# A change to a kernel

A Trainium2 kernel in raw Bass. Each change is traced through the code before it is run; then its result is given, and at the end why.

## The inputs

The reference program's inputs, by name, type and shape:

~~~text
x: float32 [32, 64, 128]
ctx_512: float32 [32, 64, 64]
L0_attn_Wq: float32 [128, 128]
L0_attn_Wk: float32 [128, 128]
L0_attn_Wv: float32 [128, 128]
L0_attn_Wo: float32 [128, 128]
L0_xattn_Wq: float32 [128, 128]
L0_xattn_bq: float32 [128]
L0_xattn_Wk: float32 [64, 128]
L0_xattn_bk: float32 [128]
L0_xattn_Wv: float32 [64, 128]
L0_xattn_bv: float32 [128]
L0_ffn_norm1_w: float32 [128]
L0_ffn_Wq: float32 [128, 128]
L0_ffn_Wk: float32 [128, 32]
L0_ffn_Wv: float32 [128, 32]
L0_ffn_Wo: float32 [128, 128]
L0_ffn_norm2_w: float32 [128]
L0_ffn_router_w: float32 [128, 8]
L0_ffn_router_b: float32 [8]
L0_ffn_W1: float32 [8, 128, 512]
L0_ffn_b1: float32 [8, 512]
L0_ffn_W2: float32 [8, 128, 512]
L0_ffn_b2: float32 [8, 512]
L0_ffn_W3: float32 [8, 512, 128]
L0_ffn_b3: float32 [8, 128]
~~~

## The kernel

This version passes the check below. Parts that the changes do not touch are left out, as marked.

~~~python
import concourse.bass as bass
from concourse import mybir
from contextlib import ExitStack
P = 128
NB, S, D = 32, 64, 128
T = NB * S // P
H, DH = 16, 8
G4, J4 = 4, 4
SLOT = P // J4
PAIRS = H // 2
VW = DH + 1
GR = 4
NG = T // GR
CD = 64
E, F, FC = 8, 512, 4
# ... lines 16 to 24 stand in the diff
ALU = mybir.AluOpType
ACT = mybir.ActivationFunctionType
X = mybir.AxisListType.X
def program(nc, a, out):
    ctx = ExitStack()
    with ctx:
        def sb(name, shape, dt=fp32):
            return ctx.enter_context(nc.sbuf_tensor(name, shape, dt))
        def sem(name):
            return ctx.enter_context(nc.semaphore(name))
        bank = [ctx.enter_context(nc.psum_tensor(f"bank{i}", [P, 512], fp32)) for i in range(8)]
        x_rows = nc.dram_tensor("x_rows", [(E + 1) * REGION, XW], fp32, kind="Internal").ap()
        y_rows = nc.dram_tensor("y_rows", [2 * ROWS, D], fp32, kind="Internal").ap()
        x_in = sb("x_in", [P, T, D])
        x_res = sb("x_res", [P, T, D])
        xT = sb("xT", [P, T * P])
# ... lines 41 to 55 left out
        w1 = sb("w1", [P, E, F])
        w2 = sb("w2", [P, E, F])
        w3 = sb("w3", [P, E, FC, D])
        rw = sb("rw", [P, E])
# ... lines 60 to 69 stand in the diff
        causal_q = sb("causal_q", [P, P], f16)
        causal_k = sb("causal_k", [P, J4, S], f16)
        rope = sb("rope", [P, 3, D // 2])
        rope_e = sb("rope_e", [P, 2, D // 2])
        rope_o = sb("rope_o", [P, 2, D // 2])
        before = sb("before", [P, P])
        ones = sb("ones", [P, P])
        expert_m8 = sb("expert_m8", [P, E])
# ... lines 78 to 84 stand in the diff
        out_row = sb("out_row", [P, T, 2])
        q_nat = sb("q_nat", [P, 2, H, SLOT])
        squares = sb("squares", [P, 2, D])
# ... lines 88 to 90 left out
        k_diag = sb("k_diag", [P, 2, G4, J4, S])
        v_diag = sb("v_diag", [P, T, PAIRS, 2, 2, VW])
        row_max = sb("row_max", [P, 2, 8])
        probs = sb("probs", [P, H, S])
# ... lines 95 to 101 left out
        s_xw = sem("xattn_weights_loaded"); s_mw = sem("moe_weights_loaded")
        s_prep = sem("zeros_set"); s_wprep = sem("weights_prepared"); s_link = sem("dve_link")
        s_plink = sem("pool_link")
        s_bi = sem("biases_loaded"); s_bp = sem("bias_parts_ready"); s_b3 = sem("bias_rows_ready")
# ... lines 106 to 108 left out
        links = {s_plink: 1}
        def link(eng, ins, sm):
            links[sm] = links.get(sm, 0) + 1
            ins.then_inc(sm, 1)
# ... lines 113 to 119 stand in the diff
                  (wkv_g[:, 1, :], a["L0_ffn_Wv"]), (wo[1][:], a["L0_ffn_Wo"])]
        def row(name):
            return a[name].rearrange("(o d) -> o d", o=1)
        def col(name):
            return a[name].rearrange("(d o) -> d o", o=1)
        with nc.Block() as block:
            @block.sync
            def _(sp):
                for dst, src in ATTN_W:
                    sp.dma_start(dst, src).then_inc(s_aw, 16)
                sp.dma_start(xT[:], a["xT"]).then_inc(s_x, 16)
                sp.dma_start(x_in[:], view(a["x"])).then_inc(s_x, 16)
                sp.dma_start(ctxT[:], a["ctxT"]).then_inc(s_ctx, 16)
                for dst, src in [(xwq[:], a["L0_xattn_Wq"]), (xwk[:], a["L0_xattn_Wk"]), (xwv[:], a["L0_xattn_Wv"]),
                                 (xbq[:], col("L0_xattn_bq")), (xbk[:], col("L0_xattn_bk")),
                                 (xbv[:], row("L0_xattn_bv").broadcast_to([P, D])),
                                 (n1w[:], row("L0_ffn_norm1_w").broadcast_to([P, D])),
                                 (n2w[:], row("L0_ffn_norm2_w").broadcast_to([P, D])),
                                 (rb[:], row("L0_ffn_router_b").broadcast_to([P, E])),
                                 (rw[:], a["L0_ffn_router_w"])]:
                    sp.dma_start(dst, src).then_inc(s_xw, 16)
# ... lines 141 to 149 stand in the diff
                    act.dma_start(dst[:], a[name]).then_inc(s_const, 16)
            @block.gpsimd
# ... lines 152 to 157 stand in the diff
                nc.vector.memset(q_nat[:], 0.0).then_inc(s_prep, 1)
                dve.wait_ge(s_aw, 16 * len(ATTN_W))
                w = wqk[0][:].rearrange("p a (h d) -> p (a h) d", d=DH)
                link(dve, nc.vector.tensor_reduce(wmean[:], w, X, ALU.add), s_link)
                link(dve, nc.vector.tensor_scalar(wmean[:], wmean[:], 1.0 / DH, None, ALU.mult), s_link)
                link(dve, nc.vector.tensor_tensor(w, w, wmean[:].unsqueeze(2).broadcast_to([P, 32, DH]), ALU.subtract), s_link)
                nc.vector.tensor_scalar(wqk[0][:, 1, :], wqk[0][:, 1, :], 1.0 / DH, None, ALU.mult)
                for dst, k, f in ((wqk[1][:, 1, :], 0, float(DH) ** -0.5), (wv[1][:], 1, 1.0)):
                    src = wkv_g[:, k, :].rearrange("p (g d) -> p g d", d=DH).unsqueeze(2).broadcast_to([P, G4, J4, DH])
                    last = nc.vector.tensor_scalar(dst.rearrange("p (g j d) -> p g j d", g=G4, j=J4), src, f, None, ALU.mult)
                last.then_inc(s_wprep, 1)
                dve.wait_ge(s_plink, 1)
# ... lines 170 to 172 left out
        def attention(k, x_src):
# ... lines 174 to 178 left out
            s_bt = sem(nm + "qkT_ready")
# ... lines 180 to 192 left out
            s_oc = sem(nm + "oT_copied")
# ... lines 194 to 197 left out
            W = P // 2
# ... lines 199 to 206 left out
            def pe_transpose_qk(pe, t, first=False):
# ... lines 208 to 218 left out
                last.then_inc(s_bt, 1)
            def pe_scores(pe, t, u):
                pe.wait_ge(s_qT, t + 1)
                pe.wait_ge(s_kd, t + 1)
                for half in range(2):
                    for g2 in range(2):
                        g = 2 * half + g2
                        dst = bank[4 + half][:, g2 * 256:(g2 + 1) * 256]
# ... lines 227 to 248 left out
            def pe_transpose_o(pe, t, qT_count):
                pe.wait_ge(s_on, t + 1)
                pe.wait_ge(s_qT, qT_count)
                nc.tensor.transpose(bank[2][:, 0:P], o_nat[:].rearrange("p h d -> p (h d)"), ident[:]).then_inc(s_ot, 1)
            def pe_out(pe, t):
                pe.wait_ge(s_oc, t + 1)
                nc.tensor.matmul(bank[3][:, 0:D], oT[:], wo[k][:], start=True, stop=True).then_inc(s_wo, 1)
            def act_slots(act, t):
# ... lines 257 to 263 left out
                for h2 in range(2):
                    src = bank[0][h2 * W:(h2 + 1) * W, 2 * D:4 * D].rearrange("p (b q h d) -> p b q h d", b=2, q=PAIRS, h=2)
# ... lines 266 to 269 left out
            def act_qT(act, t, u):
                act.wait_ge(s_bt, t + 1)
                nc.scalar.activation(qT[:, u].rearrange("p g q -> p (g q)"), bank[2][:], ACT.Copy).then_inc(s_qT, 1)
# ... lines 273 to 276 left out
            def act_probsT(act, t, half):
                act.wait_ge(s_pt, 2 * t + half + 1)
                nc.scalar.activation(probsT[:, 4 * half:4 * half + 4, :].rearrange("p h s -> p (h s)"), bank[6 + half][:],
                                     ACT.Copy).then_inc(s_ps, 1)
            def act_oT(act, t):
                act.wait_ge(s_ot, t + 1)
                nc.scalar.activation(oT[:], bank[2][:, 0:P], ACT.Copy).then_inc(s_oc, 1)
            def dve_softmax(dve, t):
                for half in range(2):
# ... lines 286 to 289 left out
                    nc.vector.tensor_tensor(probs[:, 8 * half:8 * half + 8, :], sc,
                                            row_max[:, half, :].unsqueeze(2).broadcast_to([P, 8, S]),
                                            ALU.subtract).then_inc(s_sh, 1)
            def dve_kT(dve, t, u):
                dve.wait_ge(s_bt, t + 1)
                nc.vector.tensor_reduce(kT[:, u], bank[1][:].rearrange("p (g b s) -> p g s b", g=G4, b=2), X,
                                        ALU.add).then_inc(s_kT, 1)
            def dve_var(dve, t):
# ... lines 298 to 300 left out
                nc.vector.tensor_reduce(var[:], squares[:].rearrange("p a (h d) -> p (a h) d", d=DH), X,
                                        ALU.add).then_inc(s_vr, 1)
                dve.wait_ge(s_vr, t + 1)
                nc.vector.tensor_tensor(q_nat[:, :, :, 2 * DH:2 * DH + 2].rearrange("p a h b -> p (a h) b"),
                                        var[:].unsqueeze(2).broadcast_to([P, 2 * H, 2]), vmask[:],
                                        ALU.mult).then_inc(s_var, 1)
# ... lines 307 to 321 left out
            def dve_residual(dve, t):
                dve.wait_ge(s_wo, t + 1)
                nc.vector.tensor_tensor(r_tile[:], bank[3][:, 0:D], x_src[:, t, :], ALU.add).then_inc(s_rs, 1)
# ... lines 325 to 329 left out
            def pool_xT(pool, t, buf, need):
# ... lines 331 to 333 left out
                src = xT[:, bass.ds(t * P, P)].rearrange("p (b s) -> p b s", b=2).unsqueeze(2).broadcast_to([P, 2, 2, S])
                nc.gpsimd.tensor_copy(xT_tile[:, buf], src).then_inc(s_xt, 1)
            def pool_diag(pool, t, u):
                pool.wait_ge(s_kT, t + 1)
                pool.nop(nofuse=True)
                src = kT[:, u].unsqueeze(2).broadcast_to([P, G4, J4, S])
# ... lines 340 to 342 left out
            def pe_step(pe, n, u, prev=True, nxt2=True, nxt3=True):
                pe_scores(pe, n, u)
                if prev:
                    pe_pv(pe, n - 1, prev != "first")
                if nxt2:
                    pe_transpose_qk(pe, n + 2)
                if nxt3:
                    pe_project(pe, n + 3, 1 - u)
                if prev:
                    pe_transpose_o(pe, n - 1, n + 3 if nxt2 else T)
                pe_transpose_probs(pe, n)
                if prev:
                    pe_out(pe, n - 1)
# ... lines 356 to 470 left out
        def cross_attention():
# ... lines 472 to 504 left out
            with nc.Block() as block:
# ... lines 506 to 559 left out
                def _(act):
                    act.wait_ge(s_z, 1)
                    for part, g in order:
                        b = g % 2
                        if part == "H":
# ... lines 565 to 567 left out
                            nc.scalar.activation(xaT[b][:], bank[0][:], ACT.Copy).then_inc(s_hc, 1)
                            act.wait_ge(s_q, g + 1)
                            nc.scalar.activation(xq[b][:].rearrange("p i q -> p (i q)"), bank[1][:], ACT.Identity,
                                                 bias=xbq[:, 0:1]).then_inc(s_qc, 1)
# ... lines 572 to 576 left out
                        if part == "V":
                            act.wait_ge(s_t, g + 1)
                            nc.scalar.activation(xpT[:].rearrange("p i q -> p (i q)"), bank[5][:], ACT.Copy).then_inc(s_tc, 1)
                        if part == "R":
                            act.wait_ge(s_rt, g + 1)
                            nc.scalar.activation(xT[:, g * GR * P:(g + 1) * GR * P], bank[7][:], ACT.Copy).then_inc(s_rc, 1)
                @block.vector
                def _(dve):
                    nc.vector.memset(q_nat[:, :, :, 2 * DH:2 * DH + 2], 0.0)
                    dve_mean_var(dve, stats, mean[:], rstd[:], vscr[:], EPS_LN, s_link).then_inc(s_va, 1)
                    dve.wait_ge(s_rd, 1)
                    for part, g in order:
                        b = g % 2
                        tg = tiles(g)
                        if part == "H":
# ... lines 592 to 596 left out
                            nc.vector.tensor_tensor(xv[:, tg, :], bank[3][:].rearrange("p (i d) -> p i d", i=GR),
                                                    xbv[:].unsqueeze(1).broadcast_to([P, GR, D]), ALU.add).then_inc(s_v, 1)
# ... lines 599 to 608 left out
                        if part == "V":
# ... lines 610 to 622 left out
                            dve_mean_var(dve, stats[:, tg, :], mean2[:, tg], var2[:, tg], vscr[:, tg], EPS_LN,
                                         s_link).then_inc(s_gv, 1)
                        if part == "R":
# ... lines 626 to 633 left out
                            nc.vector.tensor_scalar(ms2[:, tg], ms2[:, tg], EPS_RMS, None, ALU.add).then_inc(s_ms, 1)
# ... lines 635 to 645 left out
                            for i in range(GR):
                                t = g * GR + i
                                last = nc.vector.tensor_scalar(xr[:, i, :], xr[:, i, :], rms2[:, t:t + 1], None, ALU.mult)
                            last.then_inc(s_xr, 1)
                @block.gpsimd
                def _(pool):
# ... lines 652 to 656 left out
                    w_eo = n1w[:].rearrange("p (d e) -> p e d", e=2)
                    pool.wait_ge(s_xw, 160)
                    nc.gpsimd.tensor_tensor(rope_e[:], rope[:, 0:2, :], w_eo[:, 0, :].unsqueeze(1).broadcast_to([P, 2, D // 2]), ALU.mult)
# ... lines 660 to 670 stand in the diff
                            tg = tiles(k)
                            pool.wait_ge(s_gv, k + 1)
                            nc.gpsimd.tensor_tensor(rstd2[:, tg], var2[:, tg], neg_half[:, tg], ALU.pow).then_inc(s_gr, 1)
                        if k >= 1:
                            g = k - 1
                            tg = tiles(g)
# ... lines 677 to 679 left out
                            odd = x_in[:, tg, :].rearrange("p i (d e) -> p i e d", e=2)[:, :, 1, :]
                            nc.gpsimd.tensor_tensor(rope_b[:], odd.unsqueeze(2).broadcast_to([P, GR, 2, D // 2]),
                                                    rope_o[:].unsqueeze(1).broadcast_to([P, GR, 2, D // 2]), ALU.mult).then_inc(s_ro, 1)
                            pool.wait_ge(s_ms, g + 1)
                            nc.gpsimd.tensor_tensor(rms2[:, tg], ms2[:, tg], neg_half[:, tg], ALU.pow).then_inc(s_rr, 1)
# ... lines 685 to 687 left out
        xs_rows = freed[:, 0:T * 2 * XW].rearrange("p (t c w) -> p t c w", t=T, c=2)
# ... lines 689 to 693 left out
        top = sb("top", [P, 2, GR]); pick = sb("pick", [P, 2, GR])
        chosen = sb("chosen", [P, 2, GR, E])
        both = sb("both", [P, T, E])
# ... lines 697 to 703 stand in the diff
        eb = sb("eb", [P, NBLK]); sbk = sb("sbk", [P, NBLK]); inside = sb("inside", [P, NBLK]); rowf = sb("rowf", [P, NBLK])
        expf = sb("expf", [P, NBLK]); padf = sb("padf", [P, E])
        row_tab = sb("row_tab", [P, NBLK], i32); exp_tab = sb("exp_tab", [P, NBLK], i32); pad_tab = sb("pad_tab", [P, E], i32)
# ... lines 707 to 709 left out
        def route():
# ... lines 711 to 717 left out
            s_ch = sem("r_choices_ready")
            s_gp = sem("r_gap_ready")
            s_ge = sem("r_gap_exp")
# ... lines 721 to 726 stand in the diff
                for e in experts:
                    first = eng.value_load(pad_tab[0:1, e:e + 1], min_val=0, max_val=E * REGION - P)
                    eng.dma_start(x_rows[bass.ds(first, P), :], pad_rows[:]).then_inc(s_pad, 16)
            with nc.Block() as block:
                @block.tensor
                def _(pe):
                    def transposes(g):
                        pe.wait_ge(s_xn, g + 1)
# ... lines 735 to 740 stand in the diff
                        for i in range(GR):
                            last = nc.tensor.matmul(bank[1][:, i * E:(i + 1) * E], xnT[:, i * P:(i + 1) * P], rw[:],
                                                    start=True, stop=True)
# ... lines 744 to 747 left out
                        dst = bank[2][:, 0:GR * E]
                        nc.tensor.matmul(dst, before[:], both[:, tiles(g), :].rearrange("p t e -> p (t e)"), start=True, stop=False)
                        nc.tensor.matmul(dst, ones[:], so_far[:, tiles(g), :].rearrange("p t e -> p (t e)"), start=False,
                                         stop=True).then_inc(s_ps, 1)
                    nc.tensor.matmul(bank[3][:, 0:E], ones[:], so_far[:, T, :], start=True, stop=True).then_inc(s_cn, 1)
                @block.scalar
                def _(act):
                    def copies(g):
# ... lines 756 to 761 stand in the diff
                            copies(g + 1)
                        act.wait_ge(s_gp, g + 1)
                        nc.scalar.activation(gap[:], gap[:], ACT.Exp).then_inc(s_ge, 1)
# ... lines 765 to 767 left out
                def _(pool):
                    pool.wait_ge(s_ms, 1)
                    nc.gpsimd.tensor_tensor(rms[:], rms[:], neg_half[:], ALU.pow).then_inc(s_rr, 1)
                    for g in range(NG):
                        pool.wait_ge(s_rc, g + 1)
                        pool.wait_ge(s_sl, g + 1)
                        for i in range(GR):
                            for c in range(2):
                                pool.indirect_dma_start(
                                    out=x_rows[:, :], out_offset=bass.IndirectOffsetOnAxis(ap=slot_ids[:, g, c, i:i + 1], axis=0),
                                    in_=xs_rows[:, g * GR + i, c, :], in_offset=None).then_inc(s_xs, 16)
# ... lines 779 to 787 stand in the diff
                @block.vector
                def _(dve):
                    TT, TR, TS = nc.vector.tensor_tensor, nc.vector.tensor_reduce, nc.vector.tensor_scalar
                    def lk(ins):
                        link(dve, ins, s_link)
                    nc.vector.memset(so_far[:, 0, :], 0.0)
                    nc.vector.tensor_copy(xs_rows[:, :, :, D], out_row[:])
                    iota = expert_m8[:].unsqueeze(1).broadcast_to([P, GR, E])
                    def over_e(ap):
                        return ap.unsqueeze(2).broadcast_to([P, GR, E])
                    def normed_rows(g):
                        for i in range(GR):
                            t = g * GR + i
                            last = nc.vector.scalar_tensor_tensor(out=xs_rows[:, t, 0, 0:D], in0=x_res[:, t, :],
# ... lines 802 to 809 left out
                    nc.vector.scalar_tensor_tensor(out=rms[:], in0=sq_means[:, :, 1], scalar=0.5, in1=rms[:],
                                                   op0=ALU.mult, op1=ALU.add).then_inc(s_ms, 1)
                    dve.wait_ge(s_rr, 1)
                    normed_rows(0)
                    for g in range(NG):
                        tg = tiles(g)
# ... lines 816 to 820 left out
                        for c, src in ((0, lg), (1, lg2)):
                            lk(TR(top[:, c, :], src[:], X, ALU.max))
                            lk(TT(hit[:], src[:], over_e(top[:, c, :]), ALU.is_equal))
                            lk(TT(hit[:], hit[:], iota, ALU.mult))
                            lk(TR(pick[:, c, :], hit[:], X, ALU.min))
                            lk(TT(chosen[:, c], iota, over_e(pick[:, c, :]), ALU.is_equal))
                            if c == 0:
                                lk(nc.vector.scalar_tensor_tensor(out=lg2[:], in0=chosen[:, 0], scalar=-3.0e38, in1=lg[:],
                                                                  op0=ALU.mult, op1=ALU.add))
                        TT(gap[:], top[:, 1, :], top[:, 0, :], ALU.subtract).then_inc(s_gp, 1)
                        lk(TT(both[:, tg, :], chosen[:, 0], chosen[:, 1], ALU.add))
                        for i in range(GR):
                            t = g * GR + i
                            last = TT(so_far[:, t + 1, :], so_far[:, t, :], both[:, t, :], ALU.add)
                            if i < GR - 1:
# ... lines 836 to 844 stand in the diff
                        lk(TT(pos2[:], chosen[:], pos[:].unsqueeze(1).broadcast_to([P, 2, GR, E]), ALU.mult))
                        lk(TR(slot[:], pos2[:], X, ALU.add))
                        nc.vector.tensor_copy(slot_ids[:, g], slot[:]).then_inc(s_sl, 1)
                    dve.wait_ge(s_cn, 1)
                    lk(nc.vector.tensor_copy(cnt[:], bank[3][:, 0:E]))
                    TT(padf[:], cnt[:], expert_row[:], ALU.add)
                    lk(TT(over[:], cnt[:].unsqueeze(2).broadcast_to([P, E, T]), blk128[:].unsqueeze(1).broadcast_to([P, E, T]),
                          ALU.is_gt))
                    nc.vector.tensor_copy(pad_tab[:], padf[:])
                    lk(TR(nblk[:], over[:], X, ALU.add))
                    lk(TT(trip[:], tri[:], nblk[:].unsqueeze(1).broadcast_to([P, E, E]), ALU.mult))
                    lk(TR(ends[:], trip[:], X, ALU.add))
                    lk(TT(past[:], blk_id[:].unsqueeze(2).broadcast_to([P, NBLK, E]),
                          ends[:].unsqueeze(1).broadcast_to([P, NBLK, E]), ALU.is_ge))
                    TR(eb[:], past[:], X, ALU.add)
                    lk(TT(past2[:], past[:], nblk[:].unsqueeze(1).broadcast_to([P, NBLK, E]), ALU.mult))
                    lk(TR(sbk[:], past2[:], X, ALU.add))
                    TS(inside[:], eb[:], float(E), None, ALU.is_lt)
                    TS(expf[:], eb[:], float(E - 1), None, ALU.min)
                    lk(TT(sbk[:], blk_id[:], sbk[:], ALU.subtract))
                    lk(TT(sbk[:], sbk[:], inside[:], ALU.mult))
                    lk(TS(sbk[:], sbk[:], float(P), None, ALU.mult))
                    lk(nc.vector.scalar_tensor_tensor(out=rowf[:], in0=eb[:], scalar=float(REGION), in1=sbk[:],
                                                      op0=ALU.mult, op1=ALU.add))
                    nc.vector.tensor_copy(exp_tab[:], expf[:])
                    nc.vector.tensor_copy(row_tab[:], rowf[:]).then_inc(s_tab, 1)
        route()
        xb = [sb(f"xb{i}", [P, XW]) for i in range(2)]
# ... lines 873 to 942 stand in the diff
                pool.indirect_dma_start(out=y_rows[:, :], out_offset=bass.IndirectOffsetOnAxis(ap=dst_id[u][:, 0:1], axis=0),
                                        in_=yb[u][:], in_offset=None, bounds_check=2 * ROWS - 1,
                                        oob_is_err=False).then_inc(s_y[u], 16)
            def sp_load(sp, b, u, first=False):
                if not first:
                    sp.wait_ge(s_xt, b - 1)
                    sp.wait_ge(s_id, b - 1)
# ... lines 950 to 963 stand in the diff
                    sp.wait_ge(s_xs, 16 * 2 * T)
                    sp.wait_ge(s_pad, 16 * (E + 1))
                    sp_load(sp, 0, 0, True)
                    sp_load(sp, 1, 1, True)
                    with sp.Fori(1, N // 2) as i:
                        for u in range(2):
                            sp_load(sp, 2 * i + u, u)
# ... lines 971 to 1023 stand in the diff
                def _(pool):
                    pool_out(pool, 0, 0)
                    with pool.Fori(0, N // 2) as i:
# ... lines 1027 to 1029 left out
        yy = freed[:, 0:T * 2 * D].rearrange("p (t c d) -> p t c d", t=T, c=2)
        res = x_in
        def combine():
# ... lines 1033 to 1036 left out
            with nc.Block() as block:
                @block.sync
                def _(sp):
                    sp.wait_ge(s_y[0], 16 * ((NBLK + 1) // 2))
                    sp.wait_ge(s_y[1], 16 * (NBLK // 2))
                    src = y_rows.rearrange("(t p c) d -> p t c d", p=P, c=2)
                    for g in range(NG):
                        tg = slice(g * GR, (g + 1) * GR)
                        sp.dma_start(yy[:, tg], src[:, tg]).then_inc(s_yl[g], 16)
                    dst = view(out)
                    for g in range(NG):
                        tg = slice(g * GR, (g + 1) * GR)
                        sp.wait_ge(s_f, g + 1)
                        sp.dma_start(dst[:, tg, :], res[:, tg, :]).then_inc(s_store, 16)
                    sp.wait_ge(s_store, 16 * NG)
# ... lines 1052 to 1055 left out
                        nc.gpsimd.tensor_tensor(grstd[:], gvar[:], neg_half[:, 0:GR], ALU.pow).then_inc(s_gr, 1)
                @block.vector
                def _(dve):
# ... lines 1059 to 1071 stand in the diff
                        dve_mean_var(dve, xst, gmean[:], gvar[:], gscr[:], EPS_LN, s_link).then_inc(s_gv, 1)
                        link(dve, nc.vector.tensor_tensor(res[:, tg, :], x_res[:, tg, :], per_token(gmean[:]), ALU.subtract), s_link)
# ... lines 1074 to 1080 stand in the diff
    half = p // S
    c = {"ident": np.eye(P)}
    own = (half[:, None] == np.arange(2)[None, :]).astype(np.float64)
    c["vmask"] = np.stack([own] * H + [own * (DH * DH / (7.0 * 7.0 * DH))] * H, axis=1)
    c["slot_mask"] = np.broadcast_to((p[:, None] // SLOT == np.arange(J4)[None, :])[:, :, None], (P, J4, S))
    r = np.arange(S)
    later = (r[:, None] > (p % S)[None, :]).astype(np.float64)
    c["causal_q"] = np.vstack([later * -30512.0, later * -357.0])
    k = np.broadcast_to(np.eye(S)[:, None, :], (S, J4, S))
    c["causal_k"] = np.vstack([k * 32768.0, k * 512.0])
    assert 30512 * 32768 + 357 * 512 == 10 ** 9
    theta = np.float32(1.0) / np.float32(10000.0) ** (np.arange(D // 2, dtype=np.float32) / np.float32(D // 2))
    ang = (p % S).astype(np.float32)[:, None] * theta[None, :]
    c["rope"] = np.stack([np.cos(ang), np.sin(ang), -np.sin(ang)], axis=1)
    c["before"] = (p[:, None] < p[None, :]).astype(np.float64)
    c["expert_m8"] = np.broadcast_to(np.arange(E) - E, (P, E))
# ... lines 1097 to 1106 stand in the diff
    import concourse.bacc as bacc
    from concourse.bass_utils import run_bass_kernel_spmd as run
    nc = bacc.Bacc("TRN2", target_bir_lowering=False, num_devices=1)
    arrays = {n: np.ascontiguousarray(v) for n, v in inputs.items()}
    arrays["xT"] = np.ascontiguousarray(arrays["x"].reshape(ROWS, D).T)
    arrays["ctxT"] = np.ascontiguousarray(arrays.pop("ctx_512").reshape(ROWS, CD).T)
    for n in ("Wq", "Wk", "Wv", "Wo"):
        arrays["L0_attn_" + n] = np.ascontiguousarray(arrays["L0_attn_" + n].T)
    arrays.update(constants())
    a = {n: nc.dram_tensor(n + "_dram", v.shape, mybir.dt.from_np(v.dtype), kind="ExternalInput").ap()
# ... lines 1117 to 1121 left out
~~~

## The check

Each version is built for the chip and then run in the instruction-level simulator with its race detector on. The run must end, and the outputs must be finite and agree with the reference within bounds. A version can fail by a data race, a semaphore race, a deadlock, NaN or inf, wrong values, a read of memory that it has not written, or a refusal by the build. The simulator fills memory that was never written with NaN and refuses most reads of bytes that still belong to an earlier tile.

## Change 1, to the kernel above

~~~diff
--- before.py
+++ after.py
@@ -16,9 +16,7 @@
 ROWS = NB * S
 REGION = ROWS + P
 NBLK = (2 * ROWS + E * (P - 1)) // P
-XW = D + 1
-PIECES = P // E
-BW = (2 * F + D) // PIECES
+XW = D + 2
 EPS_LN, EPS_RMS = 1e-5, 1e-6
 fp32, bf16, f16 = mybir.dt.float32, mybir.dt.bfloat16, mybir.dt.float16
 i32, u32 = mybir.dt.int32, mybir.dt.uint32
@@ -60,10 +58,12 @@
         rb = sb("rb", [P, E])
         n1w = sb("n1w", [P, D])
         n2w = sb("n2w", [P, D])
-        bias = sb("bias", [P, BW])
-        bias_rest = sb("bias_rest", [P, BW])
-        bias_part = sb("bias_part", [P, 3, BW], bf16)
-        bias3 = sb("bias3", [3 * E, 2 * F + D], bf16)
+        bias12 = sb("bias12", [2 * E * FC, P])
+        bias_col = sb("bias_col", [P, 2, E, FC])
+        b3 = sb("b3", [E, D])
+        b3_rest = sb("b3_rest", [E, D])
+        b3_part = sb("b3_part", [E, 3, D], bf16)
+        bias3 = sb("bias3", [3, E * D], bf16)
         ident = sb("ident", [P, P])
         vmask = sb("vmask", [P, 2 * H, 2])
         slot_mask = sb("slot_mask", [P, J4, S])
@@ -78,7 +78,7 @@
         expert_row = sb("expert_row", [P, E])
         blk128 = sb("blk128", [P, T])
         blk_id = sb("blk_id", [P, NBLK])
-        expert_sel = sb("expert_sel", [3 * E, E, P], f16)
+        ones3 = sb("ones3", [3, P], bf16)
         neg_half = sb("neg_half", [P, T])
         pad_rows = sb("pad_rows", [P, XW])
         tri = sb("tri", [P, E, E])
@@ -113,7 +113,7 @@
             eng.wait_ge(sm, links[sm])
         CONSTS = [(ident, "ident"), (vmask, "vmask"), (slot_mask, "slot_mask"), (causal_q, "causal_q"),
                   (causal_k, "causal_k"), (rope, "rope"), (before, "before"), (expert_m8, "expert_m8"),
-                  (expert_row, "expert_row"), (blk128, "blk128"), (blk_id, "blk_id"), (expert_sel, "expert_sel"),
+                  (expert_row, "expert_row"), (blk128, "blk128"), (blk_id, "blk_id"),
                   (pad_rows, "pad_rows"), (tri, "tri"), (out_row, "out_row")]
         ATTN_W = [(wqk[0][:, 0, :], a["L0_attn_Wq"]), (wqk[0][:, 1, :], a["L0_attn_Wk"]), (wv[0][:], a["L0_attn_Wv"]),
                   (wo[0][:], a["L0_attn_Wo"]), (wqk[1][:, 0, :], a["L0_ffn_Wq"]), (wkv_g[:, 0, :], a["L0_ffn_Wk"]),
@@ -141,9 +141,9 @@
                 sp.dma_start(w1[:], a["L0_ffn_W1"].rearrange("e d f -> d e f")).then_inc(s_mw, 16)
                 sp.dma_start(w2[:], a["L0_ffn_W2"].rearrange("e d f -> d e f")).then_inc(s_mw, 16)
                 sp.dma_start(w3[:], a["L0_ffn_W3"].rearrange("e (c p) d -> p e c d", p=P)).then_inc(s_mw, 16)
-                for o, n in ((0, "b1"), (F // PIECES, "b2"), (2 * F // PIECES, "b3")):
-                    src = a["L0_ffn_" + n].rearrange("e (c j) -> (e c) j", c=PIECES)
-                    sp.dma_start(bias[:, o:o + src.shape[1]], src).then_inc(s_bi, 16)
+                for o, n in ((0, "b1"), (E * FC, "b2")):
+                    sp.dma_start(bias12[o:o + E * FC, :], a["L0_ffn_" + n].rearrange("e (c j) -> (e c) j", c=FC)).then_inc(s_bi, 16)
+                sp.dma_start(b3[:], a["L0_ffn_b3"]).then_inc(s_bi, 16)
             @block.scalar
             def _(act):
                 for dst, name in CONSTS:
@@ -152,6 +152,7 @@
             def _(pool):
                 nc.gpsimd.memset(v_diag[:], 0.0).then_inc(s_plink, 1)
                 nc.gpsimd.memset(neg_half[:], -0.5)
+                nc.gpsimd.memset(ones3[:], 1.0)
                 nc.gpsimd.memset(ones[:], 1.0).then_inc(s_prep, 1)
             @block.vector
             def _(dve):
@@ -660,11 +661,11 @@
                     nc.gpsimd.tensor_tensor(rope_o[:, 1, :], rope[:, 0, :], w_eo[:, 1, :], ALU.mult)
                     nc.gpsimd.tensor_tensor(rope_o[:, 0, :], rope[:, 2, :], w_eo[:, 1, :], ALU.mult).then_inc(s_rp, 1)
                     pool.wait_ge(s_bi, 48)
-                    link(pool, nc.gpsimd.tensor_copy(bias_part[:, 0, :], bias[:]), s_plink)
-                    link(pool, nc.gpsimd.tensor_tensor(bias_rest[:], bias[:], bias_part[:, 0, :], ALU.subtract), s_plink)
-                    link(pool, nc.gpsimd.tensor_copy(bias_part[:, 1, :], bias_rest[:]), s_plink)
-                    link(pool, nc.gpsimd.tensor_tensor(bias_rest[:], bias_rest[:], bias_part[:, 1, :], ALU.subtract), s_plink)
-                    nc.gpsimd.tensor_copy(bias_part[:, 2, :], bias_rest[:]).then_inc(s_bp, 1)
+                    link(pool, nc.gpsimd.tensor_copy(b3_part[:, 0, :], b3[:]), s_plink)
+                    link(pool, nc.gpsimd.tensor_tensor(b3_rest[:], b3[:], b3_part[:, 0, :], ALU.subtract), s_plink)
+                    link(pool, nc.gpsimd.tensor_copy(b3_part[:, 1, :], b3_rest[:]), s_plink)
+                    link(pool, nc.gpsimd.tensor_tensor(b3_rest[:], b3_rest[:], b3_part[:, 1, :], ALU.subtract), s_plink)
+                    nc.gpsimd.tensor_copy(b3_part[:, 2, :], b3_rest[:]).then_inc(s_bp, 1)
                     pool.wait_ge(s_rp, 1)
                     for k in range(NG + 1):
                         if k < NG:
@@ -697,7 +698,7 @@
         so_far = sb("so_far", [P, T + 1, E])
         pos = sb("pos", [P, GR, E]); pos2 = sb("pos2", [P, 2, GR, E]); slot = sb("slot", [P, 2, GR])
         slot_ids = sb("slot_ids", [P, NG, 2, GR], u32)
-        gap = sb("gap", [P, GR]); share = sb("share", [P, 2, T])
+        gap = sb("gap", [P, GR]); share0 = sb("share0", [P, GR])
         cnt = sb("cnt", [P, E]); over = sb("over", [P, E, T]); nblk = sb("nblk", [P, E])
         trip = sb("trip", [P, E, E]); ends = sb("ends", [P, E])
         past = sb("past", [P, NBLK, E]); past2 = sb("past2", [P, NBLK, E])
@@ -721,6 +722,7 @@
             s_ps = sem("r_positions_ready")
             s_sl = sem("r_slots_ready")
             s_cn = sem("r_counts_ready")
+            s_bt = sem("r_bias_columns_ready")
             def tiles(g):
                 return slice(g * GR, (g + 1) * GR)
             def pad_experts(eng, experts):
@@ -735,6 +737,7 @@
                         for i in range(GR):
                             last = nc.tensor.transpose(bank[0][:, i * P:(i + 1) * P], xs_rows[:, g * GR + i, 0, 0:D], ident[:])
                         last.then_inc(s_t, 1)
+                    nc.tensor.transpose(bank[4][:, 0:2 * E * FC], bias12[:], ident[0:2 * E * FC, 0:2 * E * FC]).then_inc(s_bt, 1)
                     transposes(0)
                     for g in range(NG):
                         pe.wait_ge(s_tc, g + 1)
@@ -756,6 +759,8 @@
                         act.wait_ge(s_t, g + 1)
                         nc.scalar.activation(xnT[:], bank[0][:], ACT.Copy).then_inc(s_tc, 1)
                         nc.scalar.activation(xs_rows[:, tiles(g), 1, 0:D], xs_rows[:, tiles(g), 0, 0:D], ACT.Copy).then_inc(s_rc, 1)
+                    act.wait_ge(s_bt, 1)
+                    nc.scalar.activation(bias_col[:].rearrange("p k e c -> p (k e c)"), bank[4][:, 0:2 * E * FC], ACT.Copy)
                     copies(0)
                     for g in range(NG):
                         if g + 1 < NG:
@@ -779,9 +784,7 @@
                 @block.sync
                 def _(sp):
                     for r in range(3):
-                        for o, w in ((0, F), (F, F), (2 * F, D)):
-                            sp.dma_start(bias3[r * E:(r + 1) * E, o:o + w].rearrange("e (c j) -> e c j", c=PIECES),
-                                         bias_part[:, r, o // PIECES:(o + w) // PIECES]).then_inc(s_b3, 16)
+                        sp.dma_start(bias3[r:r + 1, :].rearrange("o (e d) -> o e d", d=D), b3_part[:, r, :]).then_inc(s_b3, 16)
                     sp.dma_start(x_rows[E * REGION:E * REGION + P, :], pad_rows[:]).then_inc(s_pad, 16)
                     sp.wait_ge(s_tab, 1)
                     pad_experts(sp, range(E // 2))
@@ -836,9 +839,10 @@
                                 lk(last)
                         last.then_inc(s_ch, 1)
                         dve.wait_ge(s_ge, g + 1)
-                        lk(TS(share[:, 0, tg], gap[:], 1.0, None, ALU.add))
-                        lk(nc.vector.reciprocal(share[:, 0, tg], share[:, 0, tg]))
-                        TT(share[:, 1, tg], gap[:], share[:, 0, tg], ALU.mult)
+                        lk(TS(share0[:], gap[:], 1.0, None, ALU.add))
+                        lk(nc.vector.reciprocal(share0[:], share0[:]))
+                        TT(xs_rows[:, tg, 1, D + 1], gap[:], share0[:], ALU.mult)
+                        nc.vector.tensor_copy(xs_rows[:, tg, 0, D + 1], share0[:])
                         dve.wait_ge(s_ps, g + 1)
                         lk(TT(pos[:], bank[2][:, 0:GR * E].rearrange("p (t e) -> p t e", e=E),
                               expert_row[:].unsqueeze(1).broadcast_to([P, GR, E]), ALU.add))
@@ -873,70 +877,100 @@
         xbT = [sb(f"xbT{i}", [P, P]) for i in range(2)]
         act1 = [xT[:, i * F:(i + 1) * F] for i in range(2)]
         gated = [xT[:, (2 + i) * F:(3 + i) * F] for i in range(2)]
-        gT = [probs[:].rearrange("p h s -> p (h s)")[:, i * F:(i + 1) * F].rearrange("p (c q) -> p c q", c=FC) for i in range(2)]
+        diag_flat = k_diag[:].rearrange("p u g j s -> p (u g j s)")
+        w1_now = [diag_flat[:, i * F:(i + 1) * F] for i in range(2)]
+        w2_now = [diag_flat[:, (2 + i) * F:(3 + i) * F] for i in range(2)]
+        bias_now = [sb(f"bias_now{i}", [P, 2, FC]) for i in range(2)]
         yb = [sb(f"yb{i}", [P, D]) for i in range(2)]
-        dst_f = sb("dst_f", [P, NBLK])
+        meta_next = [sb(f"meta_next{i}", [P, 2]) for i in range(2)]
+        meta_now = [sb(f"meta_now{i}", [P, 2]) for i in range(2)]
         dst_id = [sb(f"dst_id{i}", [P, 1], u32) for i in range(2)]
         s_y = [sem(f"y_scattered{i}") for i in range(2)]
         def experts():
             s_ld = [sem(f"m_block_loaded{i}") for i in range(2)]
             s_xt = sem("m_xT_ready")
             s_xc = sem("m_xT_copied")
+            s_w1 = sem("m_w1_copied")
+            s_w2 = sem("m_w2_copied")
             s_h = sem("m_h_ready")
             s_a = sem("m_silu_ready")
-            s_id = sem("m_row_ids_kept")
+            s_id = sem("m_meta_kept")
+            s_mn = sem("m_meta_now")
             s_g = sem("m_gated_ready")
-            s_gt = sem("m_gT_ready")
-            s_gc = sem("m_gT_copied")
             s_o = sem("m_out_ready")
             s_oc = sem("m_out_copied")
-            def pe_xT(pe, b, u, i):
+            def pe_xT(pe, b, u, i, first=False):
                 pe.wait_ge(s_ld[u], 16 * i + 16)
+                if not first:
+                    pe.wait_ge(s_xc, b)
                 nc.tensor.transpose(bank[0][:, 0:P], xb[u][:, 0:D], ident[:]).then_inc(s_xt, 1)
-            def pe_hidden(pe, b, u):
+            def pe_hidden(pe, b, u, first=False):
+                pe.wait_ge(s_w1, b + 1)
+                pe.wait_ge(s_w2, b + 1)
                 pe.wait_ge(s_xc, b + 1)
-                e = pe.value_load(exp_tab[0:1, bass.ds(b, 1)], min_val=0, max_val=E - 1)
-                for bk, w, o in ((bank[1 + u], w1, 0), (bank[3 + u], w2, F)):
-                    nc.tensor.matmul(bk[:], expert_sel[:, e, :], bias3[:, o:o + F], start=True, stop=False)
-                    last = nc.tensor.matmul(bk[:], xbT[u][:], w[:, e, :], start=False, stop=True)
+                if not first:
+                    pe.wait_ge(s_g, b - 1)
+                for bk, w in ((bank[1 + u], w1_now[u]), (bank[3 + u], w2_now[u])):
+                    for c in range(FC):
+                        last = nc.tensor.matmul(bk[:, c * P:(c + 1) * P], w[:, c * P:(c + 1) * P], xbT[u][:],
+                                                start=True, stop=True)
                 last.then_inc(s_h, 1)
-            def pe_gT(pe, b, u, first=False):
+            def pe_down(pe, b, u, e, first=False):
                 pe.wait_ge(s_g, b + 1)
                 if not first:
-                    pe.wait_ge(s_gc, b)
+                    pe.wait_ge(s_oc, b - 1)
+                dst = bank[6 + u][:, 0:D]
+                nc.tensor.matmul(dst, ones3[:], bias3[:, bass.ds(e * D, D)], start=True, stop=False)
                 for c in range(FC):
-                    last = nc.tensor.transpose(bank[5][:, c * P:(c + 1) * P], gated[u][:, c * P:(c + 1) * P], ident[:])
-                last.then_inc(s_gt, 1)
-            def pe_down(pe, b, u, first=False):
-                pe.wait_ge(s_gc, b + 1)
+                    last = nc.tensor.matmul(dst, gated[u][:, c * P:(c + 1) * P], w3[:, e, c, :], start=False, stop=(c == FC - 1))
+                last.then_inc(s_o, 1)
+            def block_expert(eng, b):
+                return eng.value_load(exp_tab[0:1, bass.ds(b, 1)], min_val=0, max_val=E - 1)
+            def act_w1(act, b, u, e, first=False):
                 if not first:
-                    pe.wait_ge(s_oc, b - 1)
-                e = pe.value_load(exp_tab[0:1, bass.ds(b, 1)], min_val=0, max_val=E - 1)
-                dst = bank[6 + u][:, 0:D]
-                nc.tensor.matmul(dst, expert_sel[:, e, :], bias3[:, 2 * F:2 * F + D], start=True, stop=False)
-                for c in range(FC):
-                    last = nc.tensor.matmul(dst, gT[u][:, c, :], w3[:, e, c, :], start=False, stop=(c == FC - 1))
-                last.then_inc(s_o, 1)
+                    act.wait_ge(s_h, b - 1)
+                nc.scalar.activation(w1_now[u], w1[:, e, :], ACT.Copy).then_inc(s_w1, 1)
             def act_xT(act, b, u):
                 act.wait_ge(s_xt, b + 1)
                 nc.scalar.activation(xbT[u][:], bank[0][:, 0:P], ACT.Copy).then_inc(s_xc, 1)
             def act_silu(act, b, u):
                 act.wait_ge(s_h, b + 1)
-                nc.scalar.activation(act1[u], bank[1 + u][:], ACT.Silu).then_inc(s_a, 1)
-            def act_gT(act, b, u):
-                act.wait_ge(s_gt, b + 1)
-                nc.scalar.activation(gT[u].rearrange("p c q -> p (c q)"), bank[5][:], ACT.Copy).then_inc(s_gc, 1)
-            def dve_gate(dve, b, u, i):
+                for c in range(FC):
+                    r = slice(c * P, (c + 1) * P)
+                    nc.scalar.activation(act1[u][:, r], bank[1 + u][:, r], ACT.Silu, bias=bias_now[u][:, 0, c:c + 1]).then_inc(s_a, 1)
+            def dve_w2(dve, b, u, e, first=False):
+                if not first:
+                    dve.wait_ge(s_h, b - 1)
+                nc.vector.tensor_copy(w2_now[u], w2[:, e, :])
+                if not first:
+                    dve.wait_ge(s_g, b - 1)
+                nc.vector.tensor_copy(bias_now[u][:], bias_col[:, :, e, :]).then_inc(s_w2, 1)
+            def dve_keep_meta(dve, b, u, i, first=False):
+                if not first:
+                    dve.wait_ge(s_mn, b - 1)
                 dve.wait_ge(s_ld[u], 16 * i + 16)
-                nc.vector.tensor_copy(dst_f[:, bass.ds(b, 1)], xb[u][:, D:XW]).then_inc(s_id, 1)
-                dve.wait_ge(s_a, b + 1)
-                nc.vector.tensor_tensor(gated[u], act1[u], bank[3 + u][:], ALU.mult).then_inc(s_g, 1)
+                nc.vector.tensor_copy(meta_next[u][:], xb[u][:, D:XW]).then_inc(s_id, 1)
+            def dve_gate(dve, b, u, first=False):
+                if not first:
+                    dve.wait_ge(s_o, b - 1)
+                for c in range(FC):
+                    r = slice(c * P, (c + 1) * P)
+                    dve.wait_ge(s_a, FC * b + c + 1)
+                    last = nc.vector.scalar_tensor_tensor(out=gated[u][:, r], in0=bank[3 + u][:, r], scalar=bias_now[u][:, 1, c:c + 1],
+                                                          in1=act1[u][:, r], op0=ALU.add, op1=ALU.mult)
+                last.then_inc(s_g, 1)
+            def dve_meta_now(dve, b, u, first=False):
+                dve.wait_ge(s_id, b + 1)
+                if not first:
+                    dve.wait_ge(s_oc, b - 1)
+                nc.vector.tensor_copy(meta_now[u][:], meta_next[u][:]).then_inc(s_mn, 1)
             def dve_out(dve, b, u, i, first=False):
                 dve.wait_ge(s_o, b + 1)
+                dve.wait_ge(s_mn, b + 1)
                 if not first:
                     dve.wait_ge(s_y[u], 16 * i)
-                nc.vector.tensor_copy(yb[u][:], bank[6 + u][:, 0:D])
-                nc.vector.tensor_copy(dst_id[u][:], dst_f[:, bass.ds(b, 1)]).then_inc(s_oc, 1)
+                nc.vector.tensor_scalar(yb[u][:], bank[6 + u][:, 0:D], meta_now[u][:, 1:2], None, ALU.mult)
+                nc.vector.tensor_copy(dst_id[u][:], meta_now[u][:, 0:1]).then_inc(s_oc, 1)
             def pool_out(pool, b, u):
                 pool.wait_ge(s_oc, b + 1)
                 pool.nop(nofuse=True)
@@ -950,14 +984,14 @@
                 r = sp.value_load(row_tab[0:1, bass.ds(b, 1)], min_val=0, max_val=E * REGION)
                 sp.dma_start(xb[u][:], x_rows[bass.ds(r, P), :]).then_inc(s_ld[u], 16)
             N = NBLK
-            def pe_step(pe, b, u, i, down="all", nxt=True, nxt2=True):
-                if nxt:
-                    pe_hidden(pe, b + 1, 1 - u)
-                if nxt2:
+            def pe_step(pe, b, u, i, down="all", first=False):
+                if b is not None and not (isinstance(b, int) and b + 1 >= N):
+                    pe_hidden(pe, b + 1, 1 - u, first=first)
+                e = block_expert(pe, b - 1) if down else None
+                if not (isinstance(b, int) and b + 2 >= N):
                     pe_xT(pe, b + 2, u, i + 1)
-                pe_gT(pe, b, u, first=(down is None))
                 if down:
-                    pe_down(pe, b - 1, 1 - u, first=(down == "first"))
+                    pe_down(pe, b - 1, 1 - u, e, first=(down == "first"))
             with nc.Block() as block:
                 @block.sync
                 def _(sp):
@@ -971,53 +1005,61 @@
                     sp_load(sp, N - 1, (N - 1) % 2)
                 @block.tensor
                 def _(pe):
-                    pe.wait_ge(s_b3, 16 * 9)
+                    pe.wait_ge(s_b3, 16 * 3)
                     pe.wait_ge(s_mw, 48)
-                    pe_xT(pe, 0, 0, 0)
-                    pe.wait_ge(s_xc, 1)
+                    pe_xT(pe, 0, 0, 0, first=True)
                     pe_xT(pe, 1, 1, 0)
-                    pe_hidden(pe, 0, 0)
-                    pe_step(pe, 0, 0, 0, down=None)
+                    pe_hidden(pe, 0, 0, first=True)
+                    pe_step(pe, 0, 0, 0, down=None, first=True)
                     pe_step(pe, 1, 1, 0, down="first")
                     pe_step(pe, 2, 0, 1, down="first")
                     with pe.Fori(1, N // 2 - 1) as i:
                         pe_step(pe, 2 * i + 1, 1, i)
                         pe_step(pe, 2 * i + 2, 0, i + 1)
-                    pe_step(pe, N - 2, 1, N // 2 - 1, nxt2=False)
-                    pe_step(pe, N - 1, 0, N // 2, nxt=False, nxt2=False)
-                    pe_down(pe, N - 1, 0)
+                    pe_step(pe, N - 2, 1, N // 2 - 1)
+                    pe_step(pe, N - 1, 0, N // 2)
+                    pe_down(pe, N - 1, 0, block_expert(pe, N - 1))
                 @block.scalar
                 def _(act):
+                    act.wait_ge(s_mw, 48)
+                    act_w1(act, 0, 0, block_expert(act, 0), True)
+                    act_w1(act, 1, 1, block_expert(act, 1), True)
                     act_xT(act, 0, 0)
                     act_xT(act, 1, 1)
-                    act_silu(act, 0, 0)
                     with act.Fori(0, N // 2 - 1) as i:
                         for u in range(2):
-                            act_silu(act, 2 * i + u + 1, 1 - u)
+                            act_silu(act, 2 * i + u, u)
+                            act_w1(act, 2 * i + u + 2, u, block_expert(act, 2 * i + u + 2))
                             act_xT(act, 2 * i + u + 2, u)
-                            act_gT(act, 2 * i + u, u)
+                    act_silu(act, N - 3, 0)
+                    act_w1(act, N - 1, 0, block_expert(act, N - 1))
+                    act_xT(act, N - 1, 0)
                     act_silu(act, N - 2, 1)
-                    act_xT(act, N - 1, 0)
-                    act_gT(act, N - 3, 0)
                     act_silu(act, N - 1, 0)
-                    act_gT(act, N - 2, 1)
-                    act_gT(act, N - 1, 0)
                 @block.vector
                 def _(dve):
+                    dve.wait_ge(s_mw, 48)
+                    for b in range(2):
+                        dve_w2(dve, b, b, block_expert(dve, b), True)
+                    for b in range(2):
+                        dve_keep_meta(dve, b, b, 0, True)
                     nc.vector.tensor_tensor(x_res[:], x_res[:], x_in[:], ALU.add)
-                    dve_gate(dve, 0, 0, 0)
-                    dve_gate(dve, 1, 1, 0)
-                    dve_gate(dve, 2, 0, 1)
-                    dve_out(dve, 0, 0, 0, True)
-                    dve_gate(dve, 3, 1, 1)
-                    dve_out(dve, 1, 1, 0, True)
-                    with dve.Fori(2, N // 2) as i:
-                        dve_gate(dve, 2 * i, 0, i)
-                        dve_out(dve, 2 * i - 2, 0, i - 1)
-                        dve_gate(dve, 2 * i + 1, 1, i)
-                        dve_out(dve, 2 * i - 1, 1, i - 1)
-                    dve_gate(dve, N - 1, 0, N // 2)
-                    dve_out(dve, N - 3, 0, N // 2 - 1)
+                    def step(b, u, i, out="all"):
+                        dve_gate(dve, b, u, first=(out is None))
+                        if out:
+                            dve_out(dve, b - 2, u, i - 1, first=(out == "first"))
+                        dve_meta_now(dve, b, u, first=(out is None))
+                        if not (isinstance(b, int) and b + 2 >= N):
+                            dve_w2(dve, b + 2, u, block_expert(dve, b + 2))
+                            dve_keep_meta(dve, b + 2, u, i + 1)
+                    for b in range(4):
+                        step(b, b % 2, b // 2, None if b < 2 else "first")
+                    with dve.Fori(2, N // 2 - 1) as i:
+                        for u in range(2):
+                            step(2 * i + u, u, i)
+                    step(N - 3, 0, N // 2 - 1)
+                    step(N - 2, 1, N // 2 - 1)
+                    step(N - 1, 0, N // 2)
                     dve_out(dve, N - 2, 1, N // 2 - 1)
                     dve_out(dve, N - 1, 0, N // 2)
                 @block.gpsimd
@@ -1059,13 +1101,8 @@
                     for g in range(NG):
                         tg = slice(g * GR, (g + 1) * GR)
                         dve.wait_ge(s_yl[g], 16)
-                        for c in range(2):
-                            for i in range(GR):
-                                t = g * GR + i
-                                last = nc.vector.scalar_tensor_tensor(out=x_res[:, t, :], in0=yy[:, t, c, :],
-                                                                      scalar=share[:, c, t:t + 1], in1=x_res[:, t, :],
-                                                                      op0=ALU.mult, op1=ALU.add)
-                            link(dve, last, s_link)
+                        link(dve, nc.vector.tensor_tensor(yy[:, tg, 0, :], yy[:, tg, 0, :], yy[:, tg, 1, :], ALU.add), s_link)
+                        link(dve, nc.vector.tensor_tensor(x_res[:, tg, :], x_res[:, tg, :], yy[:, tg, 0, :], ALU.add), s_link)
                         for i in range(GR):
                             last = nc.vector.bn_stats(xst[:, i, :], x_res[:, g * GR + i, :])
                         link(dve, last, s_link)
@@ -1074,7 +1111,7 @@
                         dve.wait_ge(s_gr, g + 1)
                         nc.vector.tensor_tensor(res[:, tg, :], res[:, tg, :], per_token(grstd[:]), ALU.mult).then_inc(s_f, 1)
         combine()
-HALF_TYPE = ("causal_q", "causal_k", "expert_sel")
+HALF_TYPE = ("causal_q", "causal_k")
 def constants():
     import numpy as np
     p = np.arange(P)
@@ -1097,10 +1134,9 @@
     c["expert_row"] = np.broadcast_to(np.arange(E) * REGION, (P, E))
     c["blk128"] = np.broadcast_to(np.arange(T) * P, (P, T))
     c["blk_id"] = np.broadcast_to(np.arange(NBLK), (P, NBLK))
-    c["expert_sel"] = np.broadcast_to((np.arange(3 * E)[:, None] % E == np.arange(E)[None, :])[:, :, None], (3 * E, E, P))
     c["tri"] = np.broadcast_to(np.tril(np.ones((E, E))), (P, E, E))
     c["out_row"] = 2 * (np.arange(T)[None, :, None] * P + p[:, None, None]) + np.arange(2)[None, None, :]
-    c["pad_rows"] = np.concatenate([np.zeros((P, D)), np.full((P, 1), 4.0 * ROWS)], axis=1)
+    c["pad_rows"] = np.concatenate([np.zeros((P, D)), np.full((P, 1), 4.0 * ROWS), np.zeros((P, 1))], axis=1)
     return {n: np.ascontiguousarray(np.asarray(v).astype(np.float16 if n in HALF_TYPE else np.float32)) for n, v in c.items()}
 def kernel(**inputs):
     import numpy as np
~~~

### Trace

1. Hunks in order.
- XW goes 129→130; PIECES and BW go.
- `bias12`, `bias_col`, `b3*`, `bias3 [3, E*D]` and `ones3` replace the bias buffers and `expert_sel`.
- The loads still put three increments on s_bi.
- A Pool memset of `ones3` is added; the bf16 split now works on b3.
- `share` becomes `share0`, and route writes column D+1 of `xs_rows`.
- Route gains semaphore s_bt, a PE transpose into bank[4] and an ACT copy to `bias_col`.
- Three bias3 DMAs replace nine.
- The experts pipeline is rewritten: w1_now/w2_now in `k_diag`, bias_now, meta_next/meta_now, semaphores s_w1, s_w2, s_mn; s_gt, s_gc and bank[5] go.
- Combine adds two rows without shares. `pad_rows` gets a 130th column.

2. Space. Removed bytes per partition: 288+288+432+2304+2048+128+156 = 5644. Added: 512+256+512+512+768+2048+256+16+64+32, plus 12 for wider rows, about 4988. The total shrinks. `freed[:, 0:T*2*XW]` now needs 16*2*130 = 4160 elements instead of 4128; the definition of `freed` is left out, so its size is not shown. `k_diag` holds 2*4*4*64 = 2048 floats, exactly 4*F.

3. Are the biases loaded and laid out correctly? b1 goes to rows 0..31 and b2 to rows 32..63 of `bias12`, b3 to `b3`: 48 in all, and Pool does `pool.wait_ge(s_bi, 48)` in a block before route. The end of that block stands between this wait and the PE transpose. The transpose takes [64,128] with `ident[0:64, 0:64]` to [128,64]. Column k*32+e*4+c holds bias[e, c*128+partition], which is `[P, 2, E, FC]`. ACT copies after `act.wait_ge(s_bt, 1)`, and experts reads it a block later. Bank 4 has no other user in the printed route lines.

4. bias3: the destination is [1,8,128], the source `b3_part[:, r, :]` is [8,128], both bf16 and 1024 elements in the same order. A plain DMA copy may start at any partition. PE waits `16 * 3`, matching three increments. `ones3` is written by Pool in the first block. The matmul with K=3 uses bf16 on both sides; bias3 is sliced at e*D, at most 7*128+128 = 1024. It opens the group with start=True, and four fp32 matmuls accumulate over the same [128,128] output, so no bits are cleared midway.

5. Route shares. `lk(TS(share0...))` and `lk(reciprocal)` wait for themselves. The product goes to c=1 and the copy to c=0, both at column D+1. The scatter waits s_sl g+1, incremented by the later `slot_ids` copy, with linked DVE waits in between. ACT writes only columns 0:D, and ACT's copies(g) precede the s_ge increment that DVE waits for. The next write of share0 follows many links. All 16 tiles and both choices get a value, so no NaN column travels. Pads carry 0 there, and id 8192 is beyond `bounds_check`.

6. Mathematics of the experts. `w[:, c*P:(c+1)*P]` as stationary and xbT as moving give [f, token] in columns c*P of bank[1+u]. Each chunk is a single start/stop matmul, so a start clearing the bank's bits harms no open sum. Silu adds the bias per partition f, and the gate does (bank3+b2)*act1. The gated chunk [f, token] is the stationary operand against w3[:, e, c, :] with f=c*128+p, giving [token, D]. The share scales it afterwards. That matches the old arithmetic. The gate has one PSUM tensor and one SBUF tensor, which is legal on VectorE.

7. Counts, with N = 5112//128 = 39. PE: steps 0,1,2, Fori 1..17 gives 3..36, then 37, 38. hidden covers 0..38, xT 0..38 (step 36 does xT(38); 37 has b+2=39 and skips), down 0..38. ACT: the loop i 0..17 does silu 0..35, w1 and xT 2..37; the tail does silu 36, w1 38, xT 38, silu 37, 38. DVE: steps 0..3, the loop 4..35, then 36, 37, 38; w2 and keep_meta reach 38 at step 36; out 0..36 in steps, then 37, 38. All agree.

8. Could one buffer be overwritten early?
- w1_now[u] by block b: `s_h >= b-1`, so hidden(b-2) is complete; w2_now has the same wait.
- bias_now[u]: `s_g >= b-1`, and gate(b-2) had waited for all four s_a, so ACT's reads are over.
- act1[u]: silu(b) follows s_h b+1, and hidden(b) waited s_g b-1.
- Banks 1+u and 3+u are covered by that same wait.
- gated[u]: `s_o >= b-1`, down(b-2) complete.
- bank 6+u: `s_oc >= b-1`.
- bank 0: `s_xc >= b`.
- xbT[u]: ACT waits s_xt b+1; hidden(b-2) precedes xT(b) on PE, where matmuls complete in program order.

9. Are same-engine DVE reads ordered? VectorE's DRAIN does not make a read-after-write safe (the Trainium skill, VectorE page). meta_next→meta_now goes through `s_id >= b+1`; meta_now→out through `s_mn >= b+1`. bias_now→gate goes through s_w2, PE, s_h, ACT, s_a. Reuse: meta_next waits s_mn b-1, meta_now waits s_oc b-1. yb and dst_id wait s_y[u] 16*i: block 4 retires out(2) with i=1, after the scatter of block 0; out(38) waits 304 = 19 scatters of 0..36.

10. Deadlock, first trips. DVE prologue: w2(0), w2(1), keep_meta(0), (1) need only loads. ACT does w1(0), w1(1), xT(0), xT(1). PE does xT(0), xT(1), hidden(0), then hidden(1) and xT(2). Load 2 needs s_xt 1 and s_id 1, both met. ACT silu(0), w1(2), xT(2); DVE gate(0), meta_now(0), w2(2), keep_meta(2). PE step 1: hidden(2) needs s_w1=3, s_w2=3, s_xc=3, s_g=1, all met. xT(3) needs s_ld[1]=32, load 3 with s_xt 2 and s_id 2. down(0) needs s_g 1. DVE gate(2) needs s_o 1. It proceeds.

11. Middle trip b=10. PE hidden(11) needs w2(11), done in DVE step 9. That step needs gate(9), hence down(7) from PE step 8, and keep_meta(11) lies behind it. Down(9) needs s_g 10 and s_oc 8, out(7) in DVE step 9. Between PE and DVE, every dependence traced here points to an earlier step. Last: step 38 does down(37) with s_oc 36, out(35) from DVE step 37; down(38) needs s_oc 37, out(36) in step 38, which needs s_o 37. No cycle.

12. Loads: s_ld[0] reaches 16*20 = 320 and keep_meta(38) waits 16*19+16 = 320. Load b waits until xT(b-2) and keep_meta(b-2) are finished, so only one DMA per semaphore is in flight. The s_a wait is `FC*b+c+1`, at most 156, from one engine.

13. Combine: the in-place yy sum is linked, then x_res is linked, before bn_stats. The shares are already in y, and the x_in addition was done in experts.

14. Weighing: no fault is found. What stays open is the hidden size of `freed`, 32 elements larger in demand. The riskiest new access is bias_now[u], rewritten while ACT and DVE both use it; `dve.wait_ge(s_g, b - 1)` closes it. The forecast is a pass.

Verdict before the run: it passes the check (chance of passing: 85 in 100).

### Result

The version passed the check.

## Why change 1 passed

A near version failed with a data race:

~~~text
RaceCondition: Single-core race (core 0)
WRITE(xT) without proper synchronization with prior op READ(xT) which is PE instruction #1296, but this WRITE is only synchronized with PE instructions through #1294.
Prior Instruction I-3528 :  PE Matmult out=[dt.float32@bank6_set:[[512, 128], [1, 128]]] in=[dt.float32@w3_set:R[PE_tmp_3526][[4096, 128], [1, 128]], dt.float32@xT_set+1024:[[2048, 128], [1, 128]]] start_tensor_calc=False stop_tensor_calc=False tile_size=(128, 128) tile_position=(0, 0) 
[cut]
~~~

From that version to this one:

~~~diff
--- before.py
+++ after.py
@@ -1046,5 +1046,5 @@
                     nc.vector.tensor_tensor(x_res[:], x_res[:], x_in[:], ALU.add)
                     def step(b, u, i, out="all"):
-                        dve_gate(dve, b, u, first=(out != "all"))
+                        dve_gate(dve, b, u, first=(out is None))
                         if out:
                             dve_out(dve, b - 2, u, i - 1, first=(out == "first"))
~~~

The easiest place to break is the reuse of `gated[u]`, a slice of `xT`. PE step 1 issues hidden(2), then xT(3), then down(0), which reads `gated[0]`. `dve_gate` for block 2 writes `gated[0]` again. Its waits on `s_a` (9 to 12) prove that silu(2) ran, hence hidden(2), which PE issues before down(0). They say nothing of down(0). The printed guard is `dve.wait_ge(s_o, b - 1)`: for block 2 it asks `s_o` >= 1, which down(0) raises on its last matmul.

The near version passed `first=(out != "all")`, so blocks 2 and 3, whose `out` is "first", skipped that wait. `dve_out` waits for the same count, but after the gate. With `first=(out is None)` only blocks 0 and 1 skip it, and they have no earlier reader.

The message fits: PE #1296 reads `w3_set` and `xT_set+1024` into `bank6_set`. Offset 1024 is 2 * F, chunk 0 of `gated[0]`, and bank 6 is u = 0. The writer's line is cut, so gate(2) against down(0) is likely, not named. The write was ordered only through #1294, short of the reading matmul. The deciding rule, that a rewrite by another engine must be synchronized with the last reader, rests on the message; the counts come from the code.

On a chip. No chip run of this version is shown, and a pass in the simulator leaves that open.

The trace in hindsight. The forecast was right. Step 8 decided it: "gated[u]: `s_o >= b-1`, down(b-2) complete", and step 10 adds "DVE gate(2) needs s_o 1", the very wait that the near version lost for blocks 2 and 3. Step 14 called `bias_now[u]` the riskiest access instead; that guard also holds, but the near run concerned `gated`. Steps 2 and 3 touched left-out lines, the size of `freed` and other users of bank 4; the pass settles both for the checker.

To carry over. When a software pipeline peels its first trips with a flag that drops waits, check for each peeled trip whether its buffer already has an earlier reader. With two buffers, only blocks 0 and 1 may skip the wait for that reader, unless another wait ahead of the rewrite already proves that reader complete.
